# A change to a kernel

A Trainium2 kernel in raw Bass. Each change is traced through the code before it is run; then its result is given, and at the end why.

## The inputs

From the reference program:

~~~python
kernel_name = 'mk_adj_resnorm_d4_adj_r2_82d9f9'
~~~

The reference program's inputs, by name, type and shape:

~~~text
x: float32 [4096, 64]
adj: float32 [4096, 4096]
L0_gnn_weight: float32 [64, 64]
L0_gnn_bias: float32 [64]
L1_gnn_W1: float32 [64, 64]
L1_gnn_wih1: float32 [192, 64]
L1_gnn_whh1: float32 [192, 64]
L1_gnn_bih1: float32 [192]
L1_gnn_bhh1: float32 [192]
L1_gnn_W2: float32 [64, 64]
L1_gnn_wih2: float32 [192, 64]
L1_gnn_whh2: float32 [192, 64]
L1_gnn_bih2: float32 [192]
L1_gnn_bhh2: float32 [192]
L2_gnn_W: float32 [64, 64]
L3_gnn_W: float32 [64, 128]
~~~

## The kernel

This version passes the check below. Parts that the changes do not touch are left out, as marked.

~~~python
from contextlib import ExitStack
import concourse.bass as bass
from concourse import mybir
N, D = 4096, 64
P = 128
JB = N // P
GC = 512
G = N // GC
B = GC // P
Q = G // 2
JP = JB // 2
NLOAD = 16
MAX_NEIGH = 100
STEP = 128
KEEP = 127 * STEP
CUT = KEEP - MAX_NEIGH * STEP
SCALE = 256.0
GATE = 4096.0
EPS = 1e-5
LAYERS = 5
EARLY = JB - 2 * B
MASKED = (5, 2)
STEPS = []
for quad in range(G - 1, -1, -1):
    if quad in MASKED:
        STEPS.append(("quad", quad))
    else:
        STEPS += [("tile", jb) for jb in range(quad * B + B - 1, quad * B - 1, -1)]
NS = len(STEPS)
NM = len(MASKED)
ALU = mybir.AluOpType
ACT = mybir.ActivationFunctionType
AX = mybir.AxisListType.X
F32, F16, BF16 = mybir.dt.float32, mybir.dt.float16, mybir.dt.bfloat16
FP8, I16 = mybir.dt.float8e4, mybir.dt.int16
def build(nc, a):
    with ExitStack() as ctx:
        def sb(name, shape, dt=F32):
            return ctx.enter_context(nc.sbuf_tensor(name, shape, dt))
        def ps(name, shape):
            return ctx.enter_context(nc.psum_tensor(name, shape, F32))
        def sem(name):
            return ctx.enter_context(nc.semaphore(name))
        adjT = sb("adjT", [P, Q, JB, 2 * GC], FP8)
        x16 = sb("x16", [P, N], F16)
        work = sb("work", [P, 8 * GC])
        m = work[:, 0:2 * GC].rearrange("p (i c) -> p i c", i=2)
        m16 = work[:, 2 * GC:3 * GC].bitcast(F16).rearrange("p (i c) -> p i c", i=2)
        small = [work[:, 3 * GC + i * B * D:3 * GC + (i + 1) * B * D].rearrange("p (b d) -> p b d", b=B) for i in range(7)]
        wq = work[:, 0:4 * GC].bitcast(I16).rearrange("p (k c) -> p k c", k=B)
        seen = [work[:, (4 + i) * GC:(5 + i) * GC].bitcast(I16) for i in range(2)]
        seen2 = work[:, 6 * GC:7 * GC].bitcast(I16)
        dsum = [work[:, 14 * GC // 2 + i * GC // 2:14 * GC // 2 + (i + 1) * GC // 2].bitcast(FP8) for i in range(2)]
        xrow = sb("xrow", [P, JB, D])
        hrow = sb("hrow", [P, JB, D])
        S = [sb(f"S{i}", [P, JB, 2 * D], F16) for i in range(2)]
        wgt = sb("wgt", [P, 2, 2, GC], I16)
        yT = sb("yT", [P, 2, GC])
        rz0 = sb("rz", [P, B, 2 * D])
        rz = [rz0[:, :, :], wgt[:, 0, :, :].rearrange("p t c -> p (t c)").bitcast(F32).rearrange("p (b d) -> p b d", b=B)]
        nn, t1, t2, ts, z, zc, sq = small
        stat = sb("stat", [P, 3, 2 * B])
        rstd = sb("rstd", [P, 2 * B])
        mhalf = sb("mhalf", [P, JB])
        ones = sb("ones", [P, GC], BF16)
        cutw = sb("cutw", [P, P], BF16)
        degsum = sb("degsum", [P, JB])
        deg1 = sb("deg1", [P, JB])
        rdeg = sb("rdeg", [P, JB])
        scaleb = sb("scaleb", [P, B])
        dinv = sb("dinv", [P, JB])
        dinvS = sb("dinvS", [P, JB])
        consts = sb("consts", [P, 3 * P])
        tri = sb("tri", [P, P], BF16)
        fix = sb("fix", [P, P], BF16)
        tri_sum = sb("tri_sum", [P, P], BF16)
        fix_sum = sb("fix_sum", [P, P], BF16)
# ... lines 78 to 80 left out
        gate_pack = x16[:, N // 2:N].bitcast(F32)
        w_h, w_i = [gate_pack[:, 6 * D * i:6 * D * (i + 1)].rearrange("p (l c) -> p l c", l=2) for i in range(2)]
        w_m = gate_pack[:, 12 * D:16 * D].rearrange("p (l c) -> p l c", l=2)
        wx16 = sb("wx16", [P, 2, 2, 3 * D], F16)
        wm16 = sb("wm16", [P, 2, 2, 3 * D], F16)
        biases = sb("biases", [P, 13 * D])
        bias0 = biases[:, 0:D]
        gbias = biases[:, D:9 * D].rearrange("p (l c) -> p l c", l=2)
        brz = biases[:, 9 * D:13 * D].rearrange("p (l c) -> p l c", l=2)
        w_a16 = sb("w_a16", [P, 2, D], F16)
        w_o16 = sb("w_o16", [P, 2, 2, D], F16)
        identity = consts[:, 2 * P:3 * P]
        Y = [ps(f"Y{c}", [P, GC]) for c in range(4)]
        both = ps("both", [P, 2, B, 4 * D])
        gates = [both[:, c, :, :] for c in range(2)]
        V = [both[:, 1, 2 * c:2 * c + 2, :].rearrange("p b d -> p (b d)") for c in range(2)]
        def rowsum(odd, half):
            return gates[odd][:, 2 * half, :].rearrange("p (b d) -> p b d", d=D)
        wide = [hrow[:, 2 * B * i:2 * B * (i + 1), :] for i in range(3)]
        picked = [rz0[:, :, :], hrow[:, 6 * B:8 * B, :].rearrange("p b d -> p (b d)").rearrange("p (b c) -> p b c", c=P)]
        load = [sem(f"load{i}") for i in range(NLOAD)]
        first_tile = sem("first_tile")
        w_y_in = sem("w_y_in")
        bias0_in = sem("bias0_in")
        biases_in = sem("biases_in")
        gate_in = sem("gate_in")
        gate_prod = sem("gate_prod")
        gate_const = sem("gate_const")
        x_in = [sem(f"x_in{i}") for i in range(3)]
# ... lines 110 to 115 left out
        v_total = [sem(f"v_total{c}") for c in range(2)]
        dsum_ready = sem("dsum_ready")
        dsum_used = sem("dsum_used")
        dsum_step = sem("dsum_step")
        masked_ready = sem("masked_ready")
        masked_used = sem("masked_used")
        seen_step = sem("seen_step")
        deg_picked = [sem(f"deg_picked{c}") for c in range(2)]
        deg_in = sem("deg_in")
        deg_step = sem("deg_step")
        dinv_pow = sem("dinv_pow")
        dinv_ready = sem("dinv_ready")
        y_done = sem("y_done")
        y_half = sem("y_half")
        m_hi = sem("m_hi")
        m_ready = sem("m_ready")
        y0_out = [sem(f"y0_out{c}") for c in range(2)]
        y_out = sem("y_out")
        combined = sem("combined")
        own_done = sem("own_done")
        opened = sem("opened")
        seeded = sem("seeded")
        sums_read = sem("sums_read")
        rz_ready = sem("rz_ready")
        n_in = sem("n_in")
        n_ready = sem("n_ready")
        chain = sem("chain")
        var_ready = sem("var_ready")
        rstd_ready = sem("rstd_ready")
        rows0_ready = sem("rows0_ready")
        rows_ready = sem("rows_ready")
        xT_in = [sem(f"xT_in{g}") for g in range(G)]
        hi_ready = sem("hi_ready")
        t_ready = sem("t_ready")
        s_ready = sem("s_ready")
        stored = sem("stored")
        UNITS = [[(g * B, B) for g in range(G)] for _ in range(LAYERS)]
        UNITS[-1][-1:] = [(JB - B, B // 2), (JB - B // 2, B // 2)]
        def in_halves(layer, g):
            return layer in (1, 2, 3) or layer == 4 and g < G - 2
        def adj_tile(q, jb, c):
            return adjT[:, q, jb, c * GC:(c + 1) * GC]
        def bank(layer, g):
            return Y[(layer * G + g + 2) % 4] if layer else Y[g % 2]
        TURNS = {1: 16, 2: 32, 4: 48}
        CONSTS = 13
        X_PARTS = [(G - 1, G), (G - 3, G - 1), (0, G - 3)]
        X_PART = {g: i for i, (lo, hi) in enumerate(X_PARTS) for g in range(lo, hi)}
        block = ctx.enter_context(nc.Block())
        @block.sync
        def _(sp):
            for i, (lo, hi) in enumerate(X_PARTS):
                if i == 2:
                    sp.wait_ge(first_tile, 16)
                sp.dma_start(xrow[:, lo * B:hi * B, :], a["xrow"][:, lo * B:hi * B, :]).then_inc(x_in[i], 16)
            sp.wait_ge(load[3], 16)
            sp.dma_start(bias0, a["biases"][:, 0:D].to_broadcast([P, D])).then_inc(bias0_in, 16)
            sp.dma_start(w_y[:, :], a["w_y"]).then_inc(w_y_in, 16)
            sp.wait_ge(load[NLOAD - 1], 16)
            sp.dma_start(biases[:, D:13 * D], a["biases"][:, D:13 * D].to_broadcast([P, 12 * D])).then_inc(biases_in, 16)
            sp.dma_start(gate_pack, a["w_gates"]).then_inc(gate_in, 16)
            for layer in TURNS:
                for g in range(G):
                    sp.wait_ge(s_ready, layer * G + g + 1)
                    if layer > 1:
                        sp.wait_ge(combined, min(layer, 3) * G - G + g + 1)
                    sp.dma_start_transpose(x16[:, g * GC:(g + 1) * GC].rearrange("p (b r) -> p b r", b=B),
                                           S[layer % 2][:, g * B:(g + 1) * B, :].rearrange("p b d -> p (b d)"))\
                        .then_inc(xT_in[g], 16)
            for u, (b0, nb) in enumerate(UNITS[-1]):
                sp.wait_ge(rows_ready, 3 * G + u + 1)
                sp.dma_start(a["out"][:, b0:b0 + nb, :], xrow[:, b0:b0 + nb, :]).then_inc(stored, 16)
            sp.wait_ge(stored, 16 * len(UNITS[-1]))
        @block.gpsimd
        def _(pool):
            def root(n, blocks):
                pool.wait_ge(var_ready, n + 1)
                nc.gpsimd.tensor_tensor(rstd[:, 0:blocks], stat[:, 2, 0:blocks], mhalf[:, 0:blocks], ALU.pow)\
                    .then_inc(rstd_ready, 1)
            def split_rows(layer, g):
                blk = slice(g * B, (g + 1) * B)
                pool.wait_ge(rows_ready, (layer - 1) * G + g + 1)
                scale = dinvS[:, blk] if layer == 2 else scaleb[:, 0:B]
                pool.wait_ge(s_ready, (layer + 1) * G + g)
                rows = hrow if layer == 1 else xrow
                nc.gpsimd.tensor_tensor(ts[:, :, :], rows[:, blk, :], scale[:, :, None].to_broadcast([P, B, D]), ALU.mult)\
                    .then_inc(t_ready, 1)
                pool.wait_ge(t_ready, (layer - 1) * G + g + 1)
                pool.wait_ge(hi_ready, (layer - 1) * G + g + 1)
                s = S[(layer + 1) % 2][:, blk, :]
                nc.gpsimd.tensor_tensor(s[:, :, D:2 * D], ts[:, :, :], s[:, :, 0:D], ALU.subtract).then_inc(s_ready, 1)
            for q in range(Q):
                for n in range(JP):
                    i = q * JP + n
                    if i >= NLOAD:
                        pool.wait_ge(load[i % NLOAD], 16 * (i // NLOAD))
                    jp = JP - 1 - n
                    if i == 0:
                        for half, landed in ((1, first_tile), (0, load[0])):
                            pool.dma_start(adjT[:, q, 2 * jp + half, :], a["adjT"][q, jp][:, 2 * GC * half:2 * GC * (half + 1)])\
                                .then_inc(landed, 16)
                    else:
                        pool.dma_start(adjT[:, q, 2 * jp:2 * jp + 2, :], a["adjT"][q, jp]).then_inc(load[i % NLOAD], 16)
                    if q >= 2 and n == 5:
                        root(q - 2, 2 * B)
            root(Q - 2, 2 * B)
            root(Q - 1, 2 * B)
            pool.wait_ge(deg_step, 1)
            nc.gpsimd.tensor_tensor(dinv[:, :], deg1[:, :], mhalf[:, :], ALU.pow).then_inc(dinv_pow, 1)
            for g in range(G):
                split_rows(1, g)
            pool.wait_ge(dinv_ready, 2)
            for layer in (2, 3, 4):
                for g, (_, nb) in enumerate(UNITS[layer]):
                    n = Q + (layer - 2) * G + g
                    root(n, nb)
                    if layer == 2 and g < G - 1:
                        pool.wait_ge(rstd_ready, n + 1)
                        nc.gpsimd.tensor_tensor(xrow[:, g * B:(g + 1) * B, :], zc[:, :, :],
                                                rstd[:, 0:B, None].to_broadcast([P, B, D]), ALU.mult).then_inc(rows_ready, 1)
                    if layer < 4:
                        split_rows(layer, g)
        @block.scalar
        def _(act):
# ... lines 240 to 259 left out
            def hi_of_m(layer, g):
                e = layer * G + g
                act.wait_ge(y_out, e - G + 1)
                if e >= G + 2:
                    act.wait_ge(combined, e - 1)
                nc.scalar.activation(m16[D:P, e % 2, :], m[D:P, e % 2, :], ACT.Copy).then_inc(m_hi, 1)
            def hi_of_rows(layer, g):
                blk = slice(g * B, (g + 1) * B)
                hi = S[(layer + 1) % 2][:, blk, 0:D]
                if layer == 2:
                    act.wait_ge(t_ready, G + g + 1)
                    nc.scalar.activation(hi, ts[:, :, :], ACT.Copy).then_inc(hi_ready, 1)
                else:
                    act.wait_ge(rows_ready, (layer - 1) * G + g + 1)
                    rows = hrow if layer == 1 else xrow
                    nc.scalar.activation(hi, rows[:, blk, :], ACT.Copy, scale=SCALE).then_inc(hi_ready, 1)
            for q in range(Q):
                tiles = 0
                for s, (kind, at) in enumerate(STEPS):
                    for c in range(2):
                        act.wait_ge(v_done[c], q * NS + s + 1)
                        if kind == "quad":
                            e = q * NM + MASKED.index(at)
                            if e >= 2:
                                act.wait_ge(masked_ready, B * (e - 1))
# ... lines 285 to 290 left out
            def seed(layer, g):
                e = (layer - 1) * G + g
                if layer == 1 and g < 2:
                    act.wait_ge(opened, g + 1)
                    act.wait_ge(gate_const, 4)
                else:
                    act.wait_ge(n_in, e - 1)
                nc.scalar.activation(gates[g % 2][:, :, :], gbias[:, layer - 1, None, :].to_broadcast([P, B, 4 * D]), ACT.Copy)\
                    .then_inc(seeded, 1)
            def gate(layer, g):
                e = layer * G + g
                act.wait_ge(combined, e + 1)
                if e > G + 1:
                    act.wait_ge(rows_ready, e - G - 1)
                nc.scalar.activation(rz[g % 2], gates[g % 2][:, :, D:3 * D], ACT.Sigmoid, scale=1.0 / GATE)\
                    .then_inc(rz_ready, 1)
            def new(layer, g):
                act.wait_ge(n_in, (layer - 1) * G + g + 1)
                nc.scalar.activation(nn[:, :, :], t2[:, :, :], ACT.Tanh).then_inc(n_ready, 1)
            for layer in range(1, LAYERS):
# ... lines 311 to 318 left out
                for g in range(units):
                    if layer in (1, 2):
# ... lines 321 to 330 left out
                        if g >= 2:
                            hi_of_rows(layer, g - 1)
                    if layer >= 3 and g < units - 1:
                        if in_halves(layer, g + 1):
                            hi_of_m(layer, g + 1)
                        if g < units - 2:
                            take_y(layer, g + 2)
                    if layer in (1, 2) and g == 1:
                        hi_of_rows(layer, 0)
                    if layer == 3:
# ... lines 341 to 344 left out
        def _(dve):
            steps, last = [0], [0, 0]
            def did(ins):
                steps[0] += 1
                ins.then_inc(chain, 1)
            def after():
                dve.wait_ge(chain, steps[0])
            def both_halves(step, signal=None):
                for h in range(2):
                    if last[h] > 0:
                        dve.wait_ge(chain, last[h])
                    ins = step(h)
                    if h == 1 and signal is not None:
                        ins.then_inc(signal, 1)
                    else:
                        did(ins)
                        last[h] = steps[0]
            def halves(blocks):
                return [slice(h * blocks // 2, (h + 1) * blocks // 2) for h in range(2)]
            def norm(n, z, zc, sq, dst, ready, meanwhile=None):
                H = halves(z.shape[1])
                size = [P, z.shape[1] // 2, D]
                both_halves(lambda h: nc.vector.tensor_reduce(stat[:, 0, H[h]], z[:, H[h], :], AX, ALU.add))
                both_halves(lambda h: nc.vector.scalar_tensor_tensor(
                    out=zc[:, H[h], :], in0=stat[:, 0, H[h], None].to_broadcast(size), scalar=-1.0 / D,
                    in1=z[:, H[h], :], op0=ALU.mult, op1=ALU.add))
                both_halves(lambda h: nc.vector.tensor_tensor(sq[:, H[h], :], zc[:, H[h], :], zc[:, H[h], :], ALU.mult))
# ... lines 372 to 379 left out
                blocks = z.shape[1]
                nc.vector.tensor_tensor(dst, zc, rstd[:, 0:blocks, None].to_broadcast([P, blocks, D]), ALU.mult)\
                    .then_inc(ready, 1)
            def take_y(layer, g):
                e = layer * G + g
                if layer == 0:
                    dve.wait_ge(y_done, e + 1)
                    if g >= 2:
                        dve.wait_ge(combined, g - 1)
                    nc.vector.tensor_copy(yT[:, 1, :], Y[1][:, :]).then_inc(y0_out[1], 1)
                else:
                    dve.wait_ge(y_half, e - G + 1)
                    nc.vector.scalar_tensor_tensor(out=m[D:P, e % 2, :], in0=bank(layer, g)[D:P, :], scalar=1.0 / SCALE,
                                                   in1=yT[D:P, e % 2, :], op0=ALU.mult, op1=ALU.add).then_inc(y_out, 1)
            def m_lo(e):
                dve.wait_ge(m_hi, e - G + 1)
                nc.vector.tensor_tensor(m16[0:D, e % 2, :], m[D:P, e % 2, :], m16[D:P, e % 2, :], ALU.subtract)\
                    .then_inc(m_ready, 1)
            def rows0_out(q):
                dve.wait_ge(rstd_ready, q + 1)
                nc.vector.tensor_tensor(xrow[:, 2 * q * B:(2 * q + 2) * B, :], wide[1],
                                        rstd[:, :, None].to_broadcast([P, 2 * B, D]), ALU.mult).then_inc(rows0_ready, 1)
            def rows0(q, out=True):
                pair = xrow[:, 2 * q * B:(2 * q + 2) * B, :]
                dve.wait_ge(combined, 2 * q + 2)
                both_halves(lambda h: nc.vector.tensor_tensor(wide[0][:, h * B:(h + 1) * B, :], rowsum(0, h),
                                                              pair[:, h * B:(h + 1) * B, :], ALU.add))
                norm(q, wide[0], wide[1], wide[2], pair if out else None, rows0_ready)
            def pick_degree(q, c):
                dve.wait_ge(v_total[c], q + 1)
                if q >= 1:
                    dve.wait_ge(deg_in, 2 * q)
                nc.vector.tensor_tensor(picked[c], V[c][:, :].rearrange("p (b c) -> p b c", c=P),
                                        identity[:, None, :].to_broadcast([P, B, P]), ALU.mult)\
                    .then_inc(deg_picked[c], 1)
            def sum_degree(q):
                for c in range(2):
                    e = 2 * q + c
                    dve.wait_ge(deg_picked[c], q + 1)
                    nc.vector.tensor_reduce(degsum[:, e * B:(e + 1) * B], picked[c], AX, ALU.add).then_inc(deg_in, 1)
            def split_rows0(q):
                blk = slice(2 * q * B, (2 * q + 2) * B)
                dve.wait_ge(rows0_ready, q + 1)
                did(nc.vector.tensor_scalar(S[1][:, blk, 0:D], xrow[:, blk, :], SCALE, None, ALU.mult))
                after()
                nc.vector.scalar_tensor_tensor(out=S[1][:, blk, D:2 * D], in0=xrow[:, blk, :], scalar=SCALE,
                                               in1=S[1][:, blk, 0:D], op0=ALU.mult, op1=ALU.subtract).then_inc(s_ready, 2)
            def sum_quad(q, quad):
                e = q * NM + MASKED.index(quad)
                i = q * JP + 2 * (G - 1 - quad)
                a4 = [adjT[:, q, quad * B + k, :] for k in range(B)]
                if e >= 1:
                    dve.wait_ge(dsum_used, e)
                dve.wait_ge(load[i % NLOAD], 16 * (i // NLOAD + 1))
                nc.vector.tensor_tensor(dsum[0], a4[3], a4[2], ALU.add, saturate=False).then_inc(dsum_step, 1)
                i += 1
                dve.wait_ge(load[i % NLOAD], 16 * (i // NLOAD + 1))
                nc.vector.tensor_tensor(dsum[1], a4[1], a4[0], ALU.add, saturate=False).then_inc(dsum_step, 1)
                dve.wait_ge(dsum_step, 2 * e + 2)
                nc.vector.tensor_tensor(dsum[0], dsum[0], dsum[1], ALU.add, saturate=False).then_inc(dsum_ready, 1)
            def mask_quad(q, quad):
                e = q * NM + MASKED.index(quad)
                s = STEPS.index(("quad", quad))
                p0, a4 = seen[e % 2], [adjT[:, q, quad * B + k, :] for k in range(B)]
                def weights(k, seen_now):
                    if e >= 1:
                        dve.wait_ge(masked_used, B * (e - 1) + B - k)
                    nc.vector.scalar_tensor_tensor(out=wq[:, k, :], in0=seen_now, scalar=0.0, in1=a4[k], op0=ALU.max, op1=ALU.mult)\
                        .then_inc(masked_ready, 1)
                def pass_tile(k, seen_now, out):
                    nc.vector.scalar_tensor_tensor(out=out, in0=a4[k], scalar=-float(STEP), in1=seen_now, op0=ALU.mult, op1=ALU.add)\
                        .then_inc(seen_step, 1)
                for c in range(2):
                    dve.wait_ge(w_ready[c], q * NS + s + 1)
                if e >= 1:
                    dve.wait_ge(masked_ready, B * e)
                pass_tile(3, p0, seen2)
                weights(3, p0)
                dve.wait_ge(seen_step, 3 * e + 1)
                dve.wait_ge(masked_ready, B * e + 1)
                pass_tile(2, seen2, p0)
                weights(2, seen2)
                dve.wait_ge(seen_step, 3 * e + 2)
                dve.wait_ge(masked_ready, B * e + 2)
                pass_tile(1, p0, seen2)
                weights(1, p0)
                dve.wait_ge(seen_step, 3 * e + 3)
                weights(0, seen2)
# ... lines 468 to 473 left out
            for g in range(G - 1, -1, -1):
                blk = slice(g * B, (g + 1) * B)
                dve.wait_ge(x_in[X_PART[g]], 16)
                did(nc.vector.tensor_scalar(S[0][:, blk, 0:D], xrow[:, blk, :], SCALE, None, ALU.mult))
                after()
                nc.vector.scalar_tensor_tensor(out=S[0][:, blk, D:2 * D], in0=xrow[:, blk, :], scalar=SCALE,
                                               in1=S[0][:, blk, 0:D], op0=ALU.mult, op1=ALU.subtract).then_inc(s_ready, 1)
                if g == G - 1:
                    nc.vector.memset(mhalf[:, :], -0.5).then_inc(const_ready, 1)
                    nc.vector.memset(scaleb[:, :], SCALE).then_inc(const_ready, 1)
                    nc.vector.tensor_copy(eye8[:, :], consts[:, 2 * P:3 * P], saturate=False).then_inc(const_ready, 1)
                    nc.vector.memset(keep[:, :], float(KEEP)).then_inc(const_ready, 1)
                    nc.vector.scalar_tensor_tensor(out=tri_sum[:, :], in0=identity, scalar=-float(KEEP), in1=consts[:, 0:P],
                                                   op0=ALU.mult, op1=ALU.add).then_inc(const_ready, 1)
                    nc.vector.scalar_tensor_tensor(out=fix_sum[:, :], in0=identity, scalar=float(KEEP), in1=consts[:, P:2 * P],
                                                   op0=ALU.mult, op1=ALU.add).then_inc(const_ready, 1)
            dve.wait_ge(bias0_in, 16)
            dve.wait_ge(s_ready, G)
            nc.vector.tensor_tensor(xrow[:, :, :], xrow[:, :, :], bias0[:, None, :].to_broadcast([P, JB, D]), ALU.add)\
                .then_inc(bias_added, 1)
            sum_quad(0, MASKED[0])
            mask_quad(0, MASKED[0])
            dve.wait_ge(bias_added, 1)
            dve.wait_ge(w_y_in, 16)
            w_o = w_y[:, 0:2 * D].rearrange("p (l c) -> p l c", l=2)
            did(nc.vector.tensor_scalar(w_o16[:, :, 0, :], w_o, SCALE, None, ALU.mult))
            after()
            nc.vector.scalar_tensor_tensor(out=w_o16[:, :, 1, :], in0=w_o, scalar=SCALE, in1=w_o16[:, :, 0, :],
                                           op0=ALU.mult, op1=ALU.subtract).then_inc(const_ready, 1)
            did(nc.vector.tensor_scalar(w_a16[:, 0, :], w_y[:, 2 * D:3 * D], SCALE, None, ALU.mult))
            after()
            nc.vector.scalar_tensor_tensor(out=w_a16[:, 1, :], in0=w_y[:, 2 * D:3 * D], scalar=SCALE, in1=w_a16[:, 0, :],
                                           op0=ALU.mult, op1=ALU.subtract).then_inc(const_ready, 1)
            nc.vector.tensor_scalar(w_y[:, 3 * D:4 * D], w_y[:, 3 * D:4 * D], 2.0 ** (127 - MAX_NEIGH) / SCALE, None,
                                    ALU.mult).then_inc(const_ready, 1)
            def gate_weights():
                dve.wait_ge(gate_in, 16)
                did(nc.vector.tensor_scalar(wx16[:, :, 0, :], w_h, GATE / SCALE, None, ALU.mult))
                after()
                nc.vector.scalar_tensor_tensor(out=wx16[:, :, 1, :], in0=w_h, scalar=GATE / SCALE, in1=wx16[:, :, 0, :],
                                               op0=ALU.mult, op1=ALU.subtract).then_inc(gate_const, 1)
                dve.wait_ge(biases_in, 16)
                nc.vector.tensor_tensor(gbias[:, :, D:3 * D], gbias[:, :, D:3 * D], brz, ALU.add).then_inc(gate_const, 1)
                dve.wait_ge(gate_const, 2)
                nc.vector.tensor_scalar(gbias[:, :, :], gbias[:, :, :], GATE, None, ALU.mult).then_inc(gate_const, 1)
                dve.wait_ge(gate_prod, 2)
                prod = gates[0][:, 0:4:2, 0:3 * D]
                did(nc.vector.tensor_scalar(wm16[:, :, 0, :], prod, GATE, None, ALU.mult))
                after()
                nc.vector.scalar_tensor_tensor(out=wm16[:, :, 1, :], in0=prod, scalar=GATE, in1=wm16[:, :, 0, :],
                                               op0=ALU.mult, op1=ALU.subtract).then_inc(gate_const, 1)
                dve.wait_ge(gate_const, 4)
            for q in range(Q):
                if q >= 1:
                    sum_quad(q, MASKED[0])
                    rows0(q - 1)
                    split_rows0(q - 1)
                    mask_quad(q, MASKED[0])
                for quad in MASKED[1:]:
                    sum_quad(q, quad)
                    mask_quad(q, quad)
                if q == 1:
                    gate_weights()
                pick_degree(q, 0)
                pick_degree(q, 1)
                take_y(0, 2 * q + 1)
                if q < Q - 1:
                    sum_degree(q)
            rows0(Q - 1)
            split_rows0(Q - 1)
            def degrees():
                sum_degree(Q - 1)
                dve.wait_ge(deg_in, G)
                nc.vector.tensor_scalar(deg1[:, :], degsum[:, :], -1.0 / STEP, 1.0 - CUT / STEP, ALU.mult, ALU.add)\
                    .then_inc(deg_step, 1)
                dve.wait_ge(deg_step, 1)
                nc.vector.reciprocal(rdeg[:, :], deg1[:, :]).then_inc(dinv_ready, 1)
            def gated(layer, g, old):
                e = layer * G + g
                if g == 0:
                    take_y(layer, 0)
                    m_lo(e)
                if g < G - 1:
                    take_y(layer, g + 1)
                dve.wait_ge(rz_ready, e - G + 1)
                H = halves(B)
                gate_sums, rz_of = gates[g % 2], rz[g % 2]
                both_halves(lambda h: nc.vector.scalar_tensor_tensor(
                    out=t1[:, H[h], :], in0=gate_sums[:, H[h], 0:D], scalar=1.0 / GATE, in1=rz_of[:, H[h], 0:D],
                    op0=ALU.mult, op1=ALU.mult))
                both_halves(lambda h: nc.vector.scalar_tensor_tensor(
                    out=t2[:, H[h], :], in0=gate_sums[:, H[h], 3 * D:4 * D], scalar=1.0 / GATE, in1=t1[:, H[h], :],
                    op0=ALU.mult, op1=ALU.add), n_in)
                if g < G - 1:
                    m_lo(e + 1)
                dve.wait_ge(n_ready, e - G + 1)
                both_halves(lambda h: nc.vector.tensor_tensor(t1[:, H[h], :], old[:, H[h], :], nn[:, H[h], :], ALU.subtract))
                both_halves(lambda h: nc.vector.tensor_tensor(t2[:, H[h], :], t1[:, H[h], :], rz_of[:, H[h], D:2 * D], ALU.mult))
                both_halves(lambda h: nc.vector.tensor_tensor(z[:, H[h], :], t2[:, H[h], :], nn[:, H[h], :], ALU.add))
            degrees()
            for layer in range(1, LAYERS):
                if layer == 2:
                    dve.wait_ge(dinv_pow, 1)
                    nc.vector.tensor_scalar(dinvS[:, :], dinv[:, :], SCALE, None, ALU.mult).then_inc(dinv_ready, 1)
                    nc.vector.tensor_scalar(rdeg[:, :], rdeg[:, :], 1.0 / SCALE, None, ALU.mult).then_inc(dinv_ready, 1)
                    dve.wait_ge(dinv_ready, 2)
                    nc.vector.tensor_scalar(dinv[:, :], dinv[:, :], 1.0 / SCALE, None, ALU.mult).then_inc(dinv_ready, 1)
                    dve.wait_ge(dinv_ready, 4)
                for g, (b0, nb) in enumerate(UNITS[layer]):
                    e = layer * G + g
                    blk, H = slice(b0, b0 + nb), halves(nb)
                    if layer == 1:
                        gated(1, g, xrow[:, blk, :])
# ... lines 587 to 589 left out
                    if layer == 2:
                        gated(2, g, hrow[:, blk, :])
                        both_halves(lambda h: nc.vector.scalar_tensor_tensor(
                            out=z[:, H[h], :], in0=z[:, H[h], :], scalar=0.0, in1=xrow[:, blk, :][:, H[h], :],
                            op0=ALU.max, op1=ALU.add))
                    if layer >= 3 and g == 0:
                        take_y(layer, 0)
                        m_lo(e)
                    if layer == 3 and g == 0:
                        take_y(3, 1)
                    def messages():
                        if layer == 3:
                            if g < G - 1:
                                m_lo(e + 1)
                            if g < G - 2:
                                take_y(3, g + 2)
                        elif layer == 4 and in_halves(4, g + 1):
                            take_y(4, g + 1)
                    if layer == 3:
                        dve.wait_ge(combined, e + 1)
                        both_halves(lambda h: nc.vector.tensor_tensor(
                            t2[:, H[h], :], rowsum(g % 2, 0)[:, H[h], :],
                            dinv[:, blk][:, H[h], None].to_broadcast([P, nb // 2, D]), ALU.mult), sums_read)
                        dve.wait_ge(sums_read, g + 1)
                        both_halves(lambda h: nc.vector.tensor_tensor(z[:, H[h], :], t2[:, H[h], :], xrow[:, blk, :][:, H[h], :],
                                                                      ALU.add))
                    if layer == 4:
# ... lines 617 to 621 left out
                        both_halves(lambda h: nc.vector.tensor_tensor(
                            t2[:, H[h], :], rowsum(g % 2, 0)[:, H[h], :],
                            rdeg[:, blk][:, H[h], None].to_broadcast([P, nb // 2, D]), ALU.mult), sums_read)
                        dve.wait_ge(sums_read, G + g + 1)
                        both_halves(lambda h: nc.vector.tensor_tensor(z[:, H[h], :], t1[:, H[h], :], t2[:, H[h], :], ALU.add))
                    if layer == 2 and g >= 1:
                        dve.wait_ge(rows_ready, G + g)
                    norm(Q + (layer - 2) * G + g, z[:, 0:nb, :], zc[:, 0:nb, :], sq[:, 0:nb, :],
                         None if layer == 2 and g < G - 1 else xrow[:, blk, :], rows_ready,
                         messages)
                    if layer == 4 and in_halves(4, g + 1):
                        m_lo(e + 1)
        @block.tensor
        def _(pe):
            def combine(layer, g):
                e = layer * G + g
                if layer in (1, 2):
                    pe.wait_ge(seeded, e - G + 1)
                elif layer == 3 and g < 2:
                    pe.wait_ge(n_in, 2 * G - 1 + g)
                elif layer >= 3:
                    pe.wait_ge(sums_read, e - 3 * G - 1)
                b0, nb = UNITS[layer][g]
                if layer in TURNS:
                    pe.wait_ge(xT_in[min(g, G - 1)], TURNS[layer])
                if layer == 4:
                    for b in range(nb):
                        for part in range(2):
                            c0 = (b0 + b) * P
                            mm = nc.tensor.matmul(rowsum(g % 2, 1)[:, b, :], x16[:, c0:c0 + P], w_a16[:, part, :],
                                                  start=(part == 0), stop=(part == 1))
                    mm.then_inc(own_done, 1)
                if layer == 0:
                    pe.wait_ge(y0_out[g % 2], g // 2 + 1)
                    if g >= 2:
                        pe.wait_ge(rows0_ready, g // 2)
                elif in_halves(layer, g):
                    pe.wait_ge(m_ready, e - G + 1)
                else:
                    pe.wait_ge(y_out, e - G + 1)
                for b in range(nb):
                    c0 = (b0 + b) * P
                    y = yT[:, g % 2, b * P:(b + 1) * P]
                    if layer == 0:
                        mm = nc.tensor.matmul(rowsum(0, g % 2)[:, b, :], y, w_y[:, 3 * D:4 * D], start=True, stop=True)
                    if layer in (1, 2):
                        l, to = layer - 1, gates[g % 2][:, b, :]
                        for part in range(2):
                            nc.tensor.matmul(to[:, 0:3 * D], x16[:, c0:c0 + P], wx16[:, l, part, :], start=False,
                                             stop=True, skip_group_check=True)
                        for part in range(2):
                            mm = nc.tensor.matmul(to[:, D:4 * D], m16[:, g % 2, b * P:(b + 1) * P], wm16[:, l, part, :],
                                                  start=False, stop=True, skip_group_check=True)
                    if layer >= 3 and in_halves(layer, g):
                        for part in range(2):
                            mm = nc.tensor.matmul(rowsum(g % 2, 0)[:, b, :], m16[:, g % 2, b * P:(b + 1) * P],
                                                  w_o16[:, layer - 3, part, :], start=(part == 0), stop=(part == 1))
                    elif layer == 4:
                        mm = nc.tensor.matmul(rowsum(g % 2, 0)[:, b, :], y, w_y[:, D:2 * D], start=True, stop=True)
                mm.then_inc(combined, 1)
            TILES = [jb for kind, jb in STEPS if kind == "tile"]
            def weigh(q, jb, c):
                if jb == JB - 1 and q >= 1:
                    pe.wait_ge(y0_out[c], q)
                if q == 0 and jb % B == B - 1:
                    pe.wait_ge(s_ready, G - jb // B)
                mm = nc.tensor.matmul(Y[c][:, :], S[0][:, jb, :], wgt[:, c, TILES.index(jb) % 2, :].bitcast(BF16),
                                      start=(jb == JB - 1), stop=(jb == 0), skip_group_check=True)
                if jb == 0:
                    mm.then_inc(y_done, 1)
            def weigh_masked(q, quad, k, c):
                e = q * NM + MASKED.index(quad)
                if c == 0:
                    pe.wait_ge(masked_ready, B * e + B - k)
                    if q == 0 and k == B - 1:
                        pe.wait_ge(s_ready, G - quad)
                mm = nc.tensor.matmul(Y[c][:, :], S[0][:, quad * B + k, :], wq[:, k, c * GC:(c + 1) * GC].bitcast(BF16),
                                      start=False, stop=False, skip_group_check=True)
                if c == 1:
                    mm.then_inc(masked_used, 1)
            def count(q, c, s, which, stop=False):
                kind, at = STEPS[s]
                if kind == "tile":
                    return nc.tensor.matmul(V[c][:, :], (tri, fix)[which][:, :], adj_tile(q, at, c), start=False, stop=stop,
                                            skip_group_check=True)
                e = q * NM + MASKED.index(at)
                if which == 0:
                    if e == 0:
                        pe.wait_ge(const_ready, 10)
                    pe.wait_ge(dsum_ready, e + 1)
                mm = nc.tensor.matmul(V[c][:, :], (tri_sum, fix_sum)[which][:, :], dsum[0][:, c * GC:(c + 1) * GC],
                                      start=False, stop=stop, skip_group_check=True)
                if which == 1 and c == 1:
                    mm.then_inc(dsum_used, 1)
                return mm
            pe.wait_ge(const_ready, 2)
            for _ in range(6):
                nc.tensor.matmul(V[0][:, :], cutw[:, :], ones[:, :], start=True, stop=True)
            pe.wait_ge(const_ready, 3)
            FILL = {17: (0, 1), 18: (2, 3, 4), 19: (5, 6), 20: (7,), 21: (8,), 22: (9, 10), 23: (11, 12), 24: (13, 14), 25: (15,)}
            MASKED_AT = {12: ((5, 3, 0),), 13: ((5, 3, 1),), 14: ((5, 2, 0),), 15: ((5, 2, 1),), 16: ((5, 1, 0), (5, 1, 1),), 17: ((5, 0, 0), (5, 0, 1),), 20: ((2, 3, 0),), 21: ((2, 3, 1),), 22: ((2, 2, 0), (2, 2, 1),), 23: ((2, 1, 0),), 24: ((2, 1, 1),), 25: ((2, 0, 0), (2, 0, 1),)}
            def slot(q, s):
                if q >= 1 and s == 3:
                    if q == 1:
                        pe.wait_ge(const_ready, CONSTS)
                    if q == 2:
                        pe.wait_ge(gate_const, 4)
                    combine(0, 2 * q - 2)
                    combine(0, 2 * q - 1)
                if q == 1 and s == 20:
                    pe.wait_ge(rows0_ready, 1)
                    pe.wait_ge(gate_in, 16)
                    for l in range(2):
                        mm = nc.tensor.matmul(gates[0][:, 2 * l, 0:3 * D], w_m[0:D, l, :], w_i[0:D, l, :], start=True, stop=True)
                        mm.then_inc(gate_prod, 1)
                for quad, k, c in MASKED_AT.get(s, ()):
                    weigh_masked(q, quad, k, c)
                for u in FILL.get(s, ()) if q >= 1 else ():
                    jb = (q - 1) * 2 * B + u // 2
                    product(1, u % 2, jb, jb + 1)
            def layer0():
                for q in range(Q):
                    for s, (kind, at) in enumerate(STEPS):
                        if q == 0 and s == 0:
                            pe.wait_ge(first_tile, 16)
                        elif q == 0 and s == 1:
                            pe.wait_ge(load[0], 16)
                        elif kind == "tile" and at % 2 == 1:
                            i = q * JP + (JB - 1 - at) // 2
                            pe.wait_ge(load[i % NLOAD], 16 * (i // NLOAD + 1))
                        for c in range(2):
                            if s == 0:
                                if q >= 1:
                                    pe.wait_ge(deg_picked[c], q)
                                nc.tensor.matmul(V[c][:, :], cutw[:, :], ones[:, :], start=True, stop=False,
                                                 skip_group_check=True)
                            else:
                                if q == 0 and s == 1:
                                    pe.wait_ge(const_ready, 4)
                                pe.wait_ge(w_ready[c], q * NS + s)
                                count(q, c, s - 1, 1)
                            count(q, c, s, 0).then_inc(v_done[c], 1)
                            if s >= 1 and STEPS[s - 1][0] == "tile":
                                weigh(q, STEPS[s - 1][1], c)
                        slot(q, s)
                    for c in range(2):
                        pe.wait_ge(w_ready[c], (q + 1) * NS)
                        count(q, c, NS - 1, 1, stop=True).then_inc(v_total[c], 1)
                        weigh(q, 0, c)
            def product(layer, g, first, last):
                if first == last:
                    return
                if first == 0:
                    if layer == 1 and 2 <= g < 4:
                        pe.wait_ge(y0_out[g - 2], Q)
                    elif layer > 1 or g >= 4:
                        pe.wait_ge(y_out, (layer - 1) * G + g - 3)
                b0, nb = UNITS[layer][g]
                q, c0 = b0 // (2 * B), b0 % (2 * B) * P
                cols = adjT[:, q, :, c0:c0 + nb * P]
                for jb in range(first, last):
                    if g < 4 and jb % B == 0:
                        pe.wait_ge(s_ready, layer * G + jb // B + 1)
                    mm = nc.tensor.matmul(bank(layer, g)[:, 0:nb * P], S[layer % 2][:, jb, :], cols[:, jb, :],
                                          start=(jb == 0), stop=(jb == JB - 1), skip_group_check=True)
                if last == JB:
                    if layer == 3:
                        for b in range(B):
                            mm = nc.tensor.matmul(bank(layer, g)[:, b * P:(b + 1) * P], S[1][:, g * B + b, :], eye8[:, :],
                                                  start=False, stop=True, skip_group_check=True)
                    mm.then_inc(y_done, 1)
            def open_gates():
                pe.wait_ge(rows0_ready, Q)
                for half in range(2):
                    mm = nc.tensor.matmul(gates[0][:, 2 * half:2 * half + 2, :].rearrange("p b d -> p (b d)"), cutw[:, :],
                                          ones[:, :], start=True, stop=True)
                mm.then_inc(opened, 1)
                pe.wait_ge(deg_picked[0], Q)
                pe.wait_ge(deg_picked[1], Q)
                for c in range(2):
                    mm = nc.tensor.matmul(V[c][:, :], cutw[:, :], ones[:, :], start=True, stop=True)
                mm.then_inc(opened, 1)
            def layer1():
                combine(0, 6)
# ... lines 806 to 930 left out
def kernel(x, adj, L0_gnn_weight, L0_gnn_bias, L1_gnn_W1, L1_gnn_wih1, L1_gnn_whh1, L1_gnn_bih1, L1_gnn_bhh1,
# ... lines 932 to 935 left out
    def flat(v):
        return np.ascontiguousarray(v)
    def placed(v, axis, back=False):
        shape = v.shape
        v = v.reshape(*shape[:axis], G, GC, *shape[axis + 1:])
        quads = [np.take(v, quad, axis) for quad in range(G)]
        for quad in MASKED:
            u = quads[quad]
            u = u.reshape(*u.shape[:axis], *((B, P) if back else (P, B)), *u.shape[axis + 1:])
            quads[quad] = np.swapaxes(u, axis, axis + 1).reshape(quads[quad].shape)
        return np.stack(quads, axis).reshape(shape)
# ... lines 947 to 955 left out
    w_gates = np.zeros((P, 16 * D), np.float32)
    biases = np.zeros((1, 13 * D), np.float32)
    biases[0, 0:D] = np.asarray(L0_gnn_bias)
    for l, (W, wih, whh, bih, bhh) in enumerate(layers):
        n_rz = np.concatenate([whh.T[:, 2 * D:3 * D], whh.T[:, 0:2 * D]], axis=1)
        w_gates[:, 3 * D * l:3 * D * (l + 1)] = np.concatenate([n_rz, n_rz], axis=0)
        w_gates[0:D, 6 * D + 3 * D * l:6 * D + 3 * D * (l + 1)] = wih.T
        w_gates[0:D, 12 * D + 2 * D * l:12 * D + 2 * D * (l + 1)] = np.concatenate([W.T, W.T], axis=1)
        biases[0, D + 4 * D * l:D + 4 * D * (l + 1)] = np.concatenate([bhh[2 * D:3 * D], bih])
        biases[0, 9 * D + 2 * D * l:9 * D + 2 * D * (l + 1)] = bhh[0:2 * D]
    arrays = {
        "adjT": flat(adj.reshape(Q, 2 * GC, JP, 2, P).transpose(0, 2, 4, 3, 1)).reshape(Q, JP, P, 4 * GC),
        "xrow": flat(x.reshape(JB, P, D).transpose(1, 0, 2)),
        "consts": flat(np.concatenate([tri, -STEP - tri, eye], axis=1)),
        "w_y": flat(np.concatenate([w_y, w_y], axis=0)), "w_gates": w_gates, "biases": biases,
    }
    nc = bacc.Bacc("TRN2", target_bir_lowering=False, num_devices=1)
    aps = {n: nc.dram_tensor(f"in_{n}", v.shape, mybir.dt.from_np(v.dtype), kind="ExternalInput").ap()
           for n, v in arrays.items()}
    aps["out"] = nc.dram_tensor("out_rows", (P, JB, D), F32, kind="ExternalOutput").ap()
# ... lines 976 to 978 left out
    rows = flat(rows.reshape(P, JB, D).transpose(1, 0, 2)).reshape(N, D)
    return flat(placed(rows, 0, back=True))
~~~

## The check

Each version is built for the chip and then run in the instruction-level simulator with its race detector on. The run must end, and the outputs must be finite and agree with the reference within bounds. A version can fail by a data race, a semaphore race, a deadlock, NaN or inf, wrong values, a read of memory that it has not written, or a refusal by the build. The simulator fills memory that was never written with NaN and refuses most reads of bytes that still belong to an earlier tile.

## Change 1, to the kernel above

~~~diff
--- before.py
+++ after.py
@@ -19,7 +19,7 @@
 EPS = 1e-5
 LAYERS = 5
 EARLY = JB - 2 * B
-MASKED = (5, 2)
+MASKED = (6, 2)
 STEPS = []
 for quad in range(G - 1, -1, -1):
     if quad in MASKED:
@@ -168,8 +168,9 @@
                 if i == 2:
                     sp.wait_ge(first_tile, 16)
                 sp.dma_start(xrow[:, lo * B:hi * B, :], a["xrow"][:, lo * B:hi * B, :]).then_inc(x_in[i], 16)
+                if i == 0:
+                    sp.dma_start(bias0, a["biases"][:, 0:D].to_broadcast([P, D])).then_inc(bias0_in, 16)
             sp.wait_ge(load[3], 16)
-            sp.dma_start(bias0, a["biases"][:, 0:D].to_broadcast([P, D])).then_inc(bias0_in, 16)
             sp.dma_start(w_y[:, :], a["w_y"]).then_inc(w_y_in, 16)
             sp.wait_ge(load[NLOAD - 1], 16)
             sp.dma_start(biases[:, D:13 * D], a["biases"][:, D:13 * D].to_broadcast([P, 12 * D])).then_inc(biases_in, 16)
@@ -526,9 +527,10 @@
             for q in range(Q):
                 if q >= 1:
                     sum_quad(q, MASKED[0])
-                    rows0(q - 1)
+                    rows0(q - 1, False)
+                    mask_quad(q, MASKED[0])
+                    rows0_out(q - 1)
                     split_rows0(q - 1)
-                    mask_quad(q, MASKED[0])
                 for quad in MASKED[1:]:
                     sum_quad(q, quad)
                     mask_quad(q, quad)
@@ -719,7 +721,7 @@
                 nc.tensor.matmul(V[0][:, :], cutw[:, :], ones[:, :], start=True, stop=True)
             pe.wait_ge(const_ready, 3)
             FILL = {17: (0, 1), 18: (2, 3, 4), 19: (5, 6), 20: (7,), 21: (8,), 22: (9, 10), 23: (11, 12), 24: (13, 14), 25: (15,)}
-            MASKED_AT = {12: ((5, 3, 0),), 13: ((5, 3, 1),), 14: ((5, 2, 0),), 15: ((5, 2, 1),), 16: ((5, 1, 0), (5, 1, 1),), 17: ((5, 0, 0), (5, 0, 1),), 20: ((2, 3, 0),), 21: ((2, 3, 1),), 22: ((2, 2, 0), (2, 2, 1),), 23: ((2, 1, 0),), 24: ((2, 1, 1),), 25: ((2, 0, 0), (2, 0, 1),)}
+            MASKED_AT = {10: ((6, 3, 0),), 11: ((6, 3, 1),), 12: ((6, 2, 0),), 13: ((6, 2, 1),), 14: ((6, 1, 0), (6, 1, 1)), 15: ((6, 0, 0),), 16: ((6, 0, 1),), 20: ((2, 3, 0),), 21: ((2, 3, 1),), 22: ((2, 2, 0), (2, 2, 1)), 23: ((2, 1, 0),), 24: ((2, 1, 1),), 25: ((2, 0, 0), (2, 0, 1))}
             def slot(q, s):
                 if q >= 1 and s == 3:
                     if q == 1:
@@ -728,12 +730,6 @@
                         pe.wait_ge(gate_const, 4)
                     combine(0, 2 * q - 2)
                     combine(0, 2 * q - 1)
-                if q == 1 and s == 20:
-                    pe.wait_ge(rows0_ready, 1)
-                    pe.wait_ge(gate_in, 16)
-                    for l in range(2):
-                        mm = nc.tensor.matmul(gates[0][:, 2 * l, 0:3 * D], w_m[0:D, l, :], w_i[0:D, l, :], start=True, stop=True)
-                        mm.then_inc(gate_prod, 1)
                 for quad, k, c in MASKED_AT.get(s, ()):
                     weigh_masked(q, quad, k, c)
                 for u in FILL.get(s, ()) if q >= 1 else ():
~~~

### Trace

1. The diff, in order.
 - `MASKED = (6, 2)` alters `STEPS`, the `e` numbering, host `placed`, and which `adjT` quads go through `dsum` and `wq`.
 - The `bias0` DMA (semaphore `bias0_in`) moves from after `load[3]` to just after the first x part.
 - In the DVE loop, `rows0(q - 1)` becomes `rows0(q - 1, False)`; `mask_quad(q, MASKED[0])` comes next, then `rows0_out(q - 1)`, then `split_rows0(q - 1)`. Buffers: `hrow` as `wide`, `rstd`, `xrow`, `S[1]`; semaphores `rstd_ready`, `rows0_ready`, `s_ready`.
 - `MASKED_AT` gets (6,k,c) entries at steps 10 to 16; the quad 2 entries stay.
 - In `slot`, the block at q == 1, s == 20 is removed: waits on `rows0_ready` 1 and `gate_in` 16, two matmuls into `gates[0]` blocks 0 and 2, two increments of `gate_prod`.

2. Steps under the new masks. Quad 7 gives s=0..3, quad 6 is s=4, quad 5 is 5..8, quad 4 is 9..12, quad 3 is 13..16, quad 2 is s=17, quad 1 is 18..21, quad 0 is 22..25. NS stays 26, the count of single tiles stays 24, so `TILES.index(jb) % 2` still alternates. In `weigh`, jb == 31 still starts the bank and jb == 0 still stops it, since both belong to unmasked quads.

3. Are the loads for quad 6 awaited? `sum_quad(0, 6)` has i = 0 + 2*(7-6) = 2; it waits `load[2]` at 16 and then `load[3]` at 16. Pair jp = 15-2 = 13 holds tiles 26 and 27, and i = 3 holds 24 and 25: exactly `quad * B + k` for quad 6. The PE reads the quad only through `dsum` and `wq`, after `dsum_ready` and `masked_ready`. Correct.

4. Could PE at s=10 wait for weights that need a later PE step? `weigh_masked(q, 6, 3, 0)` waits `masked_ready` B*e+1. `mask_quad` waits `w_ready[c]` at q*26+5, the state after s=4. PE passes s=4 once `dsum_ready` is e+1, and for q ≥ 1 `sum_quad` precedes `rows0`. `rows0(0)` needs `combined` 2, produced in `slot` at s=3. All these lie before s=10, so no cycle arises. For q=0, the S rows need `s_ready` G-6 = 2, met by the descending g loop.

5. The mask slots across a change of q. At q=1, e=2: `weights(3)` waits `masked_used` 4*1+1 = 5, and `weights(0)` waits 8. The PE raises these at q=0 for quad 2, through s=25. Every (quad,k,c) pair occurs once in the table, with c=0 before c=1: eight for quad 6 and eight for quad 2. This count stands.

6. The moved `bias0` load. `bias0` is `biases[:, 0:D]`, disjoint from the later DMA into `D:13 * D`. DVE waits `bias0_in` 16, the semaphore's sole increment, before reading. Moving it earlier leaves that wait covering the full completion count.

7. Do `wide[1]` and `rstd` survive until `rows0_out(0)`? `mask_quad` writes `seen`, `seen2` and `wq`, all in `work`; `wide` lives in `hrow`. `rows0_out` waits `rstd_ready` q+1, and Pool's `root(0)` runs at q=2, n=5, after waiting `load[5]` at 32, a load it issued itself at i=21. That Pool wait does not depend on PE. How `norm` treats a destination of None lies in lines partly left out; the printed final layer 2 calls also pass None. `split_rows0` still waits `rows0_ready` q+1. At q=1, s=17 `product(1, 0, 0, 1)` waits `s_ready` 9, which the split raises to 10. DVE reaches it after `mask_quad(1, 6)`, needing nothing from PE past s=4.

8. The removed block. Its waits go with it, but so do its signals. Who else raises `gate_prod`? DVE at q == 1 calls `gate_weights()`, which contains `dve.wait_ge(gate_prod, 2)` before reading `prod = gates[0][:, 0:4:2, 0:3 * D]`. Within `layer0`, `slot`, `combine`, `product`, `count`, `weigh` and `weigh_masked`, all printed, no line increments `gate_prod`. The diff adds none elsewhere.

9. Could a left-out line in `layer1` or a later layer supply it? Follow the order. DVE sits in `gate_weights` during q=1, before `pick_degree(1, 0)`. PE can finish q=1: `v_total` goes to 2 without `deg_picked`. At q=2, s=0, PE executes `pe.wait_ge(deg_picked[c], q)` with value 2. The increment to 2 comes from `pick_degree(1, c)`, behind DVE's blocked wait. So PE cannot leave `layer0`. Even past that, s=3 at q=2 waits `gate_const` 4, whose fourth increment follows the same `gate_prod` wait. A signal in code after `layer0` would be unreachable. The products themselves must be matmuls, hence on PE. The left-out lines of the ACT block are not visible, but they cannot issue the tensor matmuls this wait stands for.

10. Does DVE reach that wait? `gate_in` and `biases_in` come from sync after `load[15]` reaches 16, which Pool issues without waiting. `gate_const` reaches 2 by DVE's own increments, then 3. So DVE arrives at `gate_prod` ≥ 2 with the value 0 and stays there. ACT then starves on `v_done` for q=2, and sync on later `s_ready`.

11. Weighing. The quad move, the bias load and the delayed row output each close on printed waits. The missing `gate_prod` increments stop DVE on every schedule, and PE follows at q=2. No earlier race or bad read was found up to that point. The forecast is a deadlock in layer 0, at the DVE wait on `gate_prod`.

Verdict before the run: it deadlocks (chance of passing: 3 in 100).

### Result

The version deadlocked.

~~~text
DeadlockException: Deadlock detected!
simulate(): machine quiescent with 36 timeline(s) still parked — deadlock:
  core 0 I-1473: parked on SemWait { wait: SyncWait { sync_type: semaphore, id: 121, ant_name: Some("gate_prod"), wait_mode: sem_ge_imm, wait_value: Some(2), wait_reg: None }, receive_overhead_ns: 7 }
  core 0 I-243: parked on SemWait { wait: SyncWait { sync_type: semaphore, id: 164, ant_name: Some("var_ready"), wait_mode: sem_ge_imm, wait_value: Some(2), wait_reg: None }, receive_overhead_ns: 35 }
  core 0 I-3575: parked on SemWait { wait: SyncWait { sync_type: semaphore, id: 142, ant_name: Some("deg_picked0"), wait_mode: sem_ge_imm, wait_value: Some(2), wait_reg: None }, receive_overhead_ns: 29 }
[cut]
~~~

## Trying a fix

Step 8 already found this fault: I-1473 is parked on `gate_prod` at 2, DVE's wait in `gate_weights`. I-3575 on `deg_picked0` at 2 fits step 9's PE stop, and I-243 on `var_ready` at 2 is `root(1, 2 * B)`. The list is cut.

~~~diff
--- before.py
+++ after.py
@@ -731,4 +731,10 @@
                     combine(0, 2 * q - 2)
                     combine(0, 2 * q - 1)
+                if q == 1 and s == 20:
+                    pe.wait_ge(rows0_ready, 1)
+                    pe.wait_ge(gate_in, 16)
+                    for l in range(2):
+                        mm = nc.tensor.matmul(gates[0][:, 2 * l, 0:3 * D], w_m[0:D, l, :], w_i[0:D, l, :], start=True, stop=True)
+                        mm.then_inc(gate_prod, 1)
                 for quad, k, c in MASKED_AT.get(s, ()):
                     weigh_masked(q, quad, k, c)
~~~

The two matmuls again fill `prod` and raise `gate_prod` to 2. Their `rows0_ready` wait now rests on `rows0_out(0)`, which needs `mask_quad(1, 6)`, reached after s=4, and Pool's `root(0)`, which needs no PE step past s=3; so s=20 closes no cycle. The wait also covers DVE's reads of `gates[0]`. The left-out part of `norm` and the later layers, which the deadlock hid, remain the risk, but the change barely touches them. Chance of passing: 91 in 100.

The patched version passed the check.

The run confirms that nothing else in the change fails the check; the patched version was not run on a chip. The patch cures the fault: it brings back the two products and their signal with both waits, and adds no order that the kernel before the change lacked. It gives up only the removal of the block in `slot`. The quad move, the early `bias0` load and the delayed `rows0_out` stay, though no run tested them one by one.

## Why change 1 failed

The rule comes from the code: a `wait_ge` whose increments no engine can reach never ends. Before the change, the block in `slot` raised `gate_prod` twice. Its `pe.wait_ge(rows0_ready, 1)` kept the products off `gates[0]` until `rows0(0)` had read its sums, and `pe.wait_ge(gate_in, 16)` covered the weights. The Trainium skill's page "Debugging Trainium Hangs" lists unsatisfiable semaphore waits as a cause of hangs, so a chip would hang too (not run).

The trace in hindsight. The forecast was right. Steps 8 and 9 decided it, and the message bears them out.

Step 3 is false in "reads the quad only through `dsum` and `wq`": `product` reads `adjT` directly through `cols[:, jb, :]`, up to jb = 31, so tiles 24 to 27 too.

Step 7 is false in "the printed final layer 2 calls also pass None": those for g = 0 to 6 pass None, and g = 7 passes `xrow`.

Steps 7 and 9 met left-out lines in `norm`, ACT and the layer functions. The pass of the patched version settles for the check the doubt over None, the earlier bias load and the delayed `rows0_out`.

To carry over. When a change removes a block from one engine's stream, list the increments that go with it as well as the waits, and search the other engines for waits on those semaphores. Here one remaining `gate_prod` wait stopped DVE, then PE.
